# A change to a kernel

A Trainium2 kernel in Tile. Each change is traced through the code before it is run; then its result is given, and at the end why.

## The inputs

The reference program's inputs, by name, type and shape:

~~~text
x: float32 [4, 512, 288]
cond_1152: float32 [4, 288]
L0_cond_P: float32 [288, 64]
L0_cond_W: float32 [2016, 288]
L0_cond_b: float32 [2016]
L1_cond_W_qkv: float32 [288, 864]
L1_cond_b_qkv: float32 [864]
L1_cond_W_proj: float32 [288, 288]
L1_cond_b_proj: float32 [288]
L1_cond_W_fc1: float32 [288, 1152]
L1_cond_b_fc1: float32 [1152]
L1_cond_W_fc2: float32 [1152, 288]
L1_cond_b_fc2: float32 [288]
L1_cond_W_ada: float32 [288, 1728]
L1_cond_b_ada: float32 [1728]
L2_cond_w_qkv: float32 [288, 864]
L2_cond_b_qkv: float32 [864]
L2_cond_w_proj: float32 [288, 288]
L2_cond_b_proj: float32 [288]
L2_cond_qn_g: float32 [18]
L2_cond_qn_b: float32 [18]
L2_cond_kn_g: float32 [18]
L2_cond_kn_b: float32 [18]
L2_cond_w1: float32 [288, 1152]
L2_cond_b1: float32 [1152]
L2_cond_w2: float32 [1152, 288]
L2_cond_b2: float32 [288]
L2_cond_w_ada: float32 [288, 1728]
L2_cond_b_ada: float32 [1728]
L3_cond_w_adaln: float32 [288, 1728]
L3_cond_b_adaln: float32 [1728]
L3_cond_w_qkv: float32 [288, 864]
L3_cond_b_qkv: float32 [864]
L3_cond_w_proj: float32 [288, 288]
L3_cond_b_proj: float32 [288]
L3_cond_w_gate: float32 [288, 4]
L3_cond_w1: float32 [4, 288, 1152]
L3_cond_b1: float32 [4, 1152]
L3_cond_w2: float32 [4, 1152, 288]
L3_cond_b2: float32 [4, 288]
~~~

## The kernel

This version passes the check below. Parts that the changes do not touch are left out, as marked.

~~~python
import itertools
from contextlib import ExitStack
import concourse.bass as bass
import concourse.tile as tile
from concourse import mybir
from concourse._compat import with_exitstack
from concourse.masks import make_identity
F32 = mybir.dt.float32
U32 = mybir.dt.uint32
AF = mybir.ActivationFunctionType
ALU = mybir.AluOpType
AX = mybir.AxisListType
PSUM = bass.MemoryType.PSUM
B, T, C = 4, 512, 288
NT = 4
KC, KP = 3, 96
KW, TAIL, STRIPS = 2, 32, 3
H, HD, HS = 16, 18, 32
VS = HD + 1
NG = 4
HP = 7
QP = HP * HD
QK = 2 * C
NQ = -(-QK // QP)
NO = -(-C // QP)
LO = C - (NO - 1) * QP
FF = 1152
NF = FF // 128
NE = 4
D = 64
NSK = D * (D - 1) // 2
SQUARINGS = 16
ORDER = 10
SCALE = HD ** -0.5
TS = 256
TILES = (2 * B * T + NE * (TS - 1)) // TS
EARLY = 5
HI = B * T // 128
XW = KW * 128 + STRIPS * TAIL
DIAG = 1e-30
@with_exitstack
def cond_seq_kernel(ctx: ExitStack, tc: tile.TileContext, a: dict, out: bass.AP):
# ... lines 43 to 45 left out
        def __init__(self, engine):
            self.engine = engine
        def __getattr__(self, name):
            f = getattr(self.engine, name)
            def call(*args, **kw):
                ins = f(*args, **kw)
                return tc.keep_in_program_order(ins) if pinned[0] else ins
            return call
    vector, scalar = InOrder(nc.vector), InOrder(nc.scalar)
    matmul, transpose = InOrder(nc.tensor).matmul, InOrder(nc.tensor).transpose
    dma = nc.sync.dma_start
    ctx.enter_context(nc.allow_non_contiguous_dma(reason="small vectors and padded heads"))
    const = ctx.enter_context(tc.tile_pool(name="const", bufs=1))
    wattn = ctx.enter_context(tc.tile_pool(name="wattn", bufs=2))
    wmlp = ctx.enter_context(tc.tile_pool(name="wmlp", bufs=1))
    work = ctx.enter_context(tc.tile_pool(name="work", bufs=2))
    mods = ctx.enter_context(tc.tile_pool(name="mods", bufs=1))
    ps = ctx.enter_context(tc.tile_pool(name="ps", bufs=2, space=PSUM))
    blocks = ctx.enter_context(ExitStack())
    fixed = blocks.enter_context(tc.tile_pool(name="fixed", bufs=1))
    def pmm(name):
        return ps.tile([128, 512], F32, tag="mm", name=name, bufs=3)
    def pbig(name):
        return ps.tile([128, 2, 512], F32, tag="big", name=name)
    def pacc(name):
        return ps.tile([128, 512], F32, tag="acc", name=name, bufs=1)
    def row(v):
        return v.rearrange("(o n) -> o n", o=1)
    hT = [const.tile([128, KW + 1, T], F32, name=f"hT{i}") for i in range(2)]
# ... lines 75 to 79 left out
    for b in range(B):
        xb = const.tile([128, NT, C], F32, name=f"x{b}")
        nc.scalar.dma_start(xb, a["x"][b].rearrange("(p j) c -> p j c", j=NT))
        x.append(xb)
    ident = const.tile([128, 128], F32, name="ident")
    make_identity(nc, ident)
    ones = const.tile([1, 128], F32, name="ones")
    nc.gpsimd.memset(ones, 1.0)
    eps6 = const.tile([128, 1], F32, name="eps6")
    nc.gpsimd.memset(eps6, 1e-6)
    eps5 = const.tile([128, 1], F32, name="eps5")
    nc.gpsimd.memset(eps5, 1e-5)
    varsel = const.tile([QP, HP, HD], F32, name="varsel")
# ... lines 93 to 98 left out
    scol = const.tile([QP, NQ], F32, name="scol")
# ... lines 100 to 102 left out
    def two_rows(t, c0, c1, w):
        return bass.AP(tensor=t.tensor, offset=t.offset + c0, ap=[[c1 - c0, 2], [t.ap[0][0], t.shape[0]], [1, w]])
    def kk(k):
        return KP + 1 if k == KC - 1 else KP
    def strip(i):
        return slice(i * TAIL, (i + 1) * TAIL)
    WA, WM = [], []
    def load(t, src):
        tc.keep_in_program_order(dma(t, src))
    def load_features(t, src):
        load(t[:, 0:KW, :], src[0:KW * 128].rearrange("(k p) n -> p k n", p=128))
        for i in range(STRIPS):
            load(t[strip(i), KW, :], src[KW * 128:])
    def load_attn(l, w_qkv, b_qkv, w_proj, b_proj):
        w_qkv, b_qkv, w_proj, b_proj = a[w_qkv], a[b_qkv], a[w_proj], a[b_proj]
        wqk = wattn.tile([128, KW + 1, QK], F32, tag="wqk", name=f"wqk{l}")
        load_features(wqk, w_qkv[:, 0:QK])
        wv = wattn.tile([128, KW + 1, C], F32, tag="wv", name=f"wv{l}")
        load_features(wv, w_qkv[:, QK:])
        brow = wattn.tile([1, QK], F32, tag="brow", name=f"brow{l}", bufs=1)
        load(brow, row(b_qkv[0:QK]))
        wp = wattn.tile([QP, NO, C], F32, tag="wp", name=f"wp{l}")
        nc.gpsimd.memset(wp[0:64, NO - 1, :], 0.0)
        bv = wattn.tile([QP, NO, 64], F32, tag="bv", name=f"bv{l}", bufs=1)
# ... lines 127 to 132 left out
    def to_columns(name, r):
        p = pmm(f"p_{name}")
        for m in range(NQ):
            w = min(QP, QK - m * QP)
            matmul(p[0:w, m:m + 1], r[:, m * QP:m * QP + w], ones[:, 0:1], start=True, stop=True)
        t = const.tile([QP, NQ], F32, name=name)
        nc.gpsimd.memset(t, 0.0)
        scalar.copy(t[:, 0:NQ - 1], p[0:QP, 0:NQ - 1])
        scalar.copy(t[0:w, NQ - 1:NQ], p[0:w, NQ - 1:NQ])
        return t
    def center_heads(l):
        wqk, brow = WA[l][0], WA[l][3]
        parts = wqk[:, 0:KW, :], wqk[0:STRIPS * TAIL, KW:, :]
        for i, t in enumerate([w.rearrange("p k (h d) -> p (k h) d", d=HD) for w in parts]
                              + [brow.rearrange("p (h d) -> p h d", d=HD)]):
            m = wattn.tile([t.shape[0], t.shape[1], 1], F32, tag=f"wmean{i}", name=f"wmean{i}", bufs=1)
            nc.vector.tensor_reduce(m, t, AX.X, ALU.add)
            nc.gpsimd.tensor_scalar_mul(m, m, -1.0 / HD)
            nc.gpsimd.tensor_add(t, t, m.to_broadcast(list(t.shape)))
    def projection_bias(l):
        wqk, wv, wp, brow, bv = WA[l]
        p = pmm(f"p_bv{l}")
        for m in range(NO):
            r = slice(0, QP if m < NO - 1 else LO)
            matmul(p[0:64, :C], bv[r, m, :], wp[r, m, :], start=(m == 0), stop=(m == NO - 1))
        vector.tensor_add(wp[0:64, NO - 1, :], wp[0:64, NO - 1, :], p[0:64, :C])
    def head_biases(l):
        QB[l] = to_columns(f"qkb{l}", WA[l][3])
        if l != 1:
            vector.tensor_mul(QB[l], QB[l], scol)
    QB = {}
    def load_mlp(l, w1, b1, w2, pool=None):
        w1, b1, w2 = (a[v] if isinstance(v, str) else v for v in (w1, b1, w2))
        pool = pool or wmlp
        t1 = pool.tile([128, KW + 1, FF], F32, tag="w1", name=f"w1_{l}")
        load_features(t1, w1)
        t4 = pool.tile([128, NF], F32, tag="b1", name=f"b1_{l}")
        load(t4, b1.rearrange("(f p) -> p f", p=128))
        t2 = pool.tile([128, NF, C], F32, tag="w2", name=f"w2_{l}")
        load(t2, w2.rearrange("(f p) n -> p f n", p=128))
        return t1, t2, t4
    EW = (KW + 1) * FF + NF * C + NF + C
    vw, mw = VS * H + HS - VS, 4 * HS
    store = [fixed.tile([128, max(EW, 2 * NG * T + NT * (vw + i * 2 * mw))], F32, name=f"store{i}") for i in range(2)]
    Q = [t[:, 0:NG * T].rearrange("p (g t) -> p g t", t=T) for t in store]
    K = [t[:, NG * T:2 * NG * T].rearrange("p (g t) -> p g t", t=T) for t in store]
    VW = [t[:, 2 * NG * T:2 * NG * T + NT * vw].rearrange("p (j n) -> p j n", n=vw) for t in store]
    V = [t[:, :, 0:VS * H].rearrange("p j (h r) -> p j h r", r=VS) for t in VW]
    ms = 2 * NG * T + NT * vw
    M = [store[1][:, ms + i * NT * mw:ms + (i + 1) * NT * mw].rearrange("p (j h r) -> p j h r", h=4, r=HS) for i in range(2)]
    rb = fixed.tile([QP, NO, T], F32, name="rb")
    oc = fixed.tile([QP, NO, T], F32, name="oc")
    rows = ctx.enter_context(tc.tile_pool(name="rows", bufs=1, space=bass.MemoryType.DRAM))
    zero_row = rows.tile([4, NG * T], F32, name="zero_row")
    one_row = rows.tile([4, NG * T], F32, name="one_row")
    etab = rows.tile([NE * 128, EW], F32, name="etab")
    xtab = rows.tile([B * T, XW + C], F32, name="xtab")
    mrow = rows.tile([3, B, C], F32, name="mrow")
# ... lines 191 to 210 left out
    scT = const.tile([KP + 1, KC, B], F32, name="scT")
# ... lines 212 to 217 left out
    gtab = rows.tile([6 * B, C], F32, name="gtab")
    btab = rows.tile([2, B, C], F32, name="btab")
    md = mods.tile([128, C], F32, name="md")
    nc.gpsimd.memset(md, 0.0)
    was = {}
    def load_ada(n):
        w, bias = (("L1_cond_W_ada", "L1_cond_b_ada"), ("L2_cond_w_ada", "L2_cond_b_ada"),
                   ("L3_cond_w_adaln", "L3_cond_b_adaln"))[n // 2]
        wa = was[n] = borrow(n % 2, f"wa{n}", KP + 1, 3 * KC * C).rearrange("p (k n) -> p k n", k=KC)
        cols = slice(n % 2 * 3 * C, (n % 2 + 1) * 3 * C)
        load(wa[0:KP], a[w][:, cols].rearrange("(k p) n -> p k n", p=KP))
        load(wa[KP:KP + 1, KC - 1, :], row(a[bias][cols]))
    def borrow(i, name, p, n):
        shape, tag = (([128, KW + 1, FF], "w1"), ([128, NF, C], "w2"))[i]
        t = wmlp.tile(shape, F32, tag=tag, name=name)
        return t.rearrange("p k n -> p (k n)")[0:p, 0:n]
    def modulations(ns):
        for n in ns:
            l, half = divmod(n, 2)
            if half == 0:
                mt = mts[l] = const.tile([128, 4, KW + 1, B], F32, name=f"modT{l}")
                nc.gpsimd.memset(mt, 0.0)
            gr = mods.tile([B, C], F32, tag="gr", name=f"gr{n}")
            p = pmm(f"p_mod{n}")
            for k in range(KC):
                for s in range(3):
                    matmul(p[s * 32:s * 32 + B, :C], scT[0:kk(k), k, :],
                           was[n][0:kk(k), k, s * C:(s + 1) * C], start=(k == 0), stop=(k == KC - 1))
                yield 0.5
            for s in range(2):
                q = (2 * half + s) * 32
                scalar.copy(md[q:q + B], p[s * 32:s * 32 + B, :C])
            scalar.copy(gr, p[64:64 + B, :C])
            dma(gtab[n * B:(n + 1) * B], gr)
            if half and l < 2:
                br = mods.tile([B, C], F32, tag="br", name=f"br{l}")
                load(br, row(a[("L1_cond_b_fc2", "L2_cond_b2")[l]]).to_broadcast([B, C]))
                nc.gpsimd.tensor_mul(br, br, gr)
                dma(btab[l], br)
            if n == 5:
                dma(mrow.rearrange("s b c -> (s b) c")[0:B], md[64:64 + B])
                dma(mrow.rearrange("s b c -> (s b) c")[B:2 * B], md[96:96 + B])
                dma(mrow.rearrange("s b c -> (s b) c")[2 * B:], gr)
            if n + 2 < 6:
                load_ada(n + 2)
            if half:
                pt = pmm(f"p_modT{l}")
                for k in range(KW + 1):
                    w = 128 if k < KW else TAIL
                    transpose(pt[:w, k * 128:(k + 1) * 128], md[:, k * 128:k * 128 + w], ident)
                    for i in range(1 if k < KW else STRIPS):
                        scalar.copy(mts[l][i * TAIL:i * TAIL + w, :, k, :],
                                    pt[:w, k * 128:(k + 1) * 128].rearrange("p (s r) -> p s r", r=32)[:, :, :B])
                for s in (1, 3):
                    nc.gpsimd.tensor_scalar_add(mts[l][:, s], mts[l][:, s], 1.0)
                modT.append(mts[l])
                yield 0.6
    mts = {}
    def preload():
        tc.keep_in_program_order(nc.scalar.preload_act_table_set("natural_log_exp_and_others"))
    def to_featT(dst, b, src, scale, bias, strips):
        for k in range(KW + 1):
            p = pmm(f"p_t{b}_{k}")
            w = 128 if k < KW else TAIL
            for j in range(NT):
                transpose(p[:w, j * 128:(j + 1) * 128], src[j][:, k * 128:k * 128 + w], ident)
            for i in range(1 if k < KW else strips):
                r = slice(i * TAIL, i * TAIL + w)
                scalar.activation(dst[r, k, :], p[:w, :], AF.Identity, bias=bias[r, k, b:b + 1], scale=scale[r, k, b:b + 1])
            yield
    with tc.tile_pool(name="l0", bufs=1) as l0, tc.tile_pool(name="l0w", bufs=2) as l0w, \
            tc.tile_pool(name="scratch", bufs=1, space=bass.MemoryType.DRAM) as scratch:
        X = l0.tile([D, 2 * D], F32, name="X")
        At = l0.tile([D, C], F32, name="At")
        Wt = l0.tile([D, D], F32, name="Wt")
# ... lines 293 to 302 left out
        minus = l0.tile([D, D], F32, name="minus")
# ... lines 304 to 306 left out
        Fm = l0.tile([D, D], F32, name="Fm")
        Nm = l0.tile([D, D], F32, name="Nm")
        Rh = l0.tile([D, D], F32, name="Rh")
        Hs = l0.tile([D, D], F32, name="Hs")
        def to_all(name, i, src):
            p = pbig(name)[:D, 0, :src.shape[-1]]
            matmul(p, ident[:D, i:i + 1].to_broadcast([D, D]), src, start=True, stop=True)
            return p
        def gram_step(i):
            bc = to_all(f"g_bc{i}", i, X[:, i:i + D + 1])
            rn = l0w.tile([D, 1], F32, tag="rn", name=f"rn{i}")
            vector.reciprocal(rn, bc[:, 0:1])
            vector.scalar_tensor_tensor(Fm[:, i:i + 1], X[:, i:i + 1], rn, minus[:, i:i + 1], ALU.mult, ALU.mult)
            vector.scalar_tensor_tensor(X[:, i + 1:i + D + 1], bc[:, 1:], Fm[:, i:i + 1],
                                        X[:, i + 1:i + D + 1], ALU.mult, ALU.add)
            scalar.activation(Nm[:, i:i + 1], bc[:, 0:1], AF.Sqrt, scale=0.25)
            nc.gpsimd.tensor_mul(Rh[:, i:i + 1], Fm[:, i:i + 1], Nm[:, i:i + 1])
        def sign_step(i, bc):
            h = Hs[:, i:i + 1]
            vector.tensor_scalar(h, bc[:, 0:1], 0.0, 0.5, ALU.is_lt, ALU.subtract)
            if i == D - 1:
                return
            st = l0w.tile([D, 4], F32, tag="st", name=f"st{i}")
            den, rec, num, c = (st[:, n:n + 1] for n in range(4))
            vector.tensor_scalar(den, bc[:, 0:1], h, Nm[:, i:i + 1], ALU.mult, ALU.subtract)
            vector.scalar_tensor_tensor(num, Wt[:, i:i + 1], h, Rh[:, i:i + 1], ALU.mult, ALU.add)
            vector.reciprocal(rec, den)
            vector.scalar_tensor_tensor(c, num, rec, minus[:, i:i + 1], ALU.mult, ALU.mult)
            vector.scalar_tensor_tensor(Wt[:, i + 1:], bc[:, 1:], c, Wt[:, i + 1:], ALU.mult, ALU.add)
        def skew_and_exp():
            WT = [borrow(0, "WT0", KP, NSK + 1), borrow(1, "WT1", KP, NSK + 1),
                  l0.tile([KP + 1, NSK + 1], F32, name="WT2")]
# ... lines 339 to 343 left out
            for g in range(4):
                wr = l0w.tile([126, 4, C], F32, tag="wr", name=f"wr{g}")
# ... lines 346 to 366 left out
            vs = l0.tile([128, 504], F32, name="vs")
            vd = scratch.tile([B, NSK + 8], F32, name="vd")
# ... lines 369 to 372 left out
            up = l0.tile([D, B, D], F32, name="up")
# ... lines 374 to 391 left out
            S = l0.tile([128, 4, D], F32, name="S")
# ... lines 393 to 400 left out
            def products(name, left, right):
                p = pacc(name)
                for m in range(4):
                    for h in range(2):
                        r = slice(h * D, (h + 1) * D)
                        matmul(p[r, m * D:(m + 1) * D], left[r, (m + 2) % 4, :], right[r, m, :],
                                         start=True, stop=True)
                return p[:, :4 * D]
            E = S
            for n in range(ORDER, 1, -1):
                p = products(f"p_ser{n}", S, E)
                E = l0w.tile([128, 4, D], F32, tag="E", name=f"ser{n}")
# ... lines 413 to 415 left out
            for n in range(SQUARINGS):
                p = products(f"p_sq{n}", E, E)
                E2 = l0w.tile([128, 4, D], F32, tag="E", name=f"sq{n}")
# ... lines 419 to 422 left out
                E = E2
            Eb = l0.tile([D, B, D], F32, name="Eb")
# ... lines 425 to 430 left out
        QT = mods.tile([D, C], F32, name="QT")
        def project_P():
            for n in range(2):
                xT = []
                for b in (2 * n, 2 * n + 1):
                    t = wattn.tile([128, KW + 1, QK], F32, tag="wqk", name=f"xT{b}")
# ... lines 437 to 455 left out
        def first_modulations():
            while column[0] < 41:
                yield
            for _ in modulations(range(2)):
                yield
                yield
# ... lines 462 to 486 left out
        dg = l0.tile([D, 2], F32, name="dg")
        norm, sign4 = dg[:, 0:1], dg[:, 1:2]
        junk = l0.tile([D, D], F32, name="junk")
        pt = pmm("p_E")
        transpose(pt[:D, :D], X[:, D:], ident[:D, :D])
        Em = l0.tile([D, D], F32, name="Em")
# ... lines 493 to 502 left out
    def rotate(n):
        ts = []
        for h in range(2):
            p = pmm(f"p_RU{2 * n + h}")
            matmul(p[:D, :C], Es[:, 2 * n + h, :], QT, start=True, stop=True)
            t = work.tile([128, C], F32, tag="gated", name=f"RU{2 * n + h}", bufs=3)
            scalar.mul(t[:D], p[:D, :C], rnorm)
            ts.append(t)
        yield 0.6
        e = work.tile([128, C], F32, tag="gate", name=f"EU{n}")
        p = pmm(f"p_EU{n}")
        for h in range(2):
            matmul(p[h * D:(h + 1) * D, :C], XD, ts[h][:D], start=True, stop=True)
        scalar.copy(e, p[:, :C])
        yield 0.6
        for j in range(NT):
            ps = pmm(f"p_xr{2 * n}_{j}"), pacc(f"p_xr{2 * n + 1}_{j}")
            for h in range(2):
                r = slice(h * D, (h + 1) * D)
                matmul(ps[h][:, :C], zP[r, n, j * 128:(j + 1) * 128], e[r], start=True, stop=True)
            for h in range(2):
                xb = x[2 * n + h][:, j, :]
                vector.tensor_add(xb, ps[h][:, :C], xb)
            yield 0.6
    NB, LOOK = 3 * B, 10
    def normalize(l, part, b, after=None):
        xn = []
        mv = work.tile([128, NT, 2], F32, tag="mv", name=f"mv{l}_{part}_{b}")
        for j in range(NT):
            while after is not None and (after, j) not in done:
                yield False
            s6 = work.tile([128, 6], F32, tag="s6", name=f"s6_{l}_{part}_{b}_{j}", bufs=4)
            vector.bn_stats(s6, x[b][:, j, :])
            vector.bn_aggr(mv[:, j, :], s6)
            yield True
        r = work.tile([128, 2, NT], F32, tag="rstd", name=f"rstd{l}_{part}_{b}")
        y, t, var = r[:, 0, :], r[:, 1, :], mv[:, :, 1]
        scalar.activation(y, var, AF.Ln, bias=eps6)
        scalar.activation(y, y, AF.Exp, scale=-0.5)
        yield True
        vector.scalar_tensor_tensor(t, var, 1e-6, y, ALU.add, ALU.mult)
        vector.tensor_mul(t, t, y)
        vector.tensor_scalar(t, t, -0.5, 1.5, ALU.mult, ALU.add)
        vector.tensor_mul(y, y, t)
        yield True
        for j in range(NT):
            t = work.tile([128, C], F32, tag="xn", name=f"xn{l}_{part}_{b}_{j}", bufs=8)
            vector.tensor_scalar(t, x[b][:, j, :], mv[:, j, 0:1], y[:, j:j + 1], ALU.subtract, ALU.mult)
            xn.append(t)
            yield True
        XN[l, part, b] = xn
    XN, done = {}, set()
    def layernorm(l, part, b, dst, norm):
        for _ in norm:
            pass
        for _ in to_featT(dst, b, XN.pop((l, part, b)), modT[l][:, 2 * part + 1], modT[l][:, 2 * part], 2 + part):
            yield 0.6
    def load_gates(n):
        l, b = divmod(n, B)
        GT[n] = []
        for part in range(2 if l < 2 else 1):
            t = work.tile([128, C], F32, tag="gate", name=f"gate{l}_{part}_{b}")
            r = (2 * l + part) * B + b
            load(t, gtab[r:r + 1].to_broadcast([128, C]))
            GT[n].append(t)
        if l < 2:
            t = work.tile([128, C], F32, tag="gb", name=f"gb{l}_{b}", bufs=1)
            load(t, btab[l, b:b + 1].to_broadcast([128, C]))
            GT[n].append(t)
    GT = {}
    def add_gated(l, part, b, j, src, g):
        t = work.tile([128, C], F32, tag="gated", name=f"gated{l}_{part}_{b}_{j}", bufs=3)
        vector.tensor_mul(t, src, g)
        nc.gpsimd.tensor_add(x[b][:, j, :], x[b][:, j, :], t)
    def hidden(pool, tag, bufs, l, b, h, w1, b1, func, between=lambda: None):
        gs = []
        for f0 in range(0, NF, 3):
# ... lines 580 to 587 left out
            for i in range(3):
                f = f0 + i
                if f % 2 == 0:
                    t = pool.tile([128, 2, T], F32, tag=tag, name=f"hid{l}_{b}_{f}", bufs=bufs)
# ... lines 592 to 596 left out
    def mlp_out(l, b, j, gs, w2):
        p = pmm(f"p_y{l}_{b}_{j}")
        for f in range(NF):
            matmul(p[:, :C], gs[f][:, j * 128:(j + 1) * 128], w2[:, f, :], start=(f == 0), stop=(f == NF - 1))
        return p[:, :C]
    def gather(t, tab, i):
        tc.keep_in_program_order(nc.gpsimd.indirect_dma_start(t, None, tab, bass.IndirectOffsetOnAxis(ap=i, axis=0)))
    def gather_weights(t):
        gather(store[t % 2][:, 0:EW], etab, widx[:, t:t + 1])
    def expert_tile(w):
        t1, t2, t3, t4 = 0, (KW + 1) * FF, (KW + 1) * FF + NF * C, (KW + 1) * FF + NF * C + NF
        return (w[:, t1:t2].rearrange("p (k n) -> p k n", n=FF), w[:, t2:t3].rearrange("p (f c) -> p f c", c=C),
                w[:, t3:t4], w[:, t4:t4 + C])
    def fill_table(part):
        e, part = divmod(part, 2)
        t1, t2, t3, t4 = expert_tile(etab[e * 128:(e + 1) * 128])
        w1 = a["L3_cond_w1"][e]
        if part == 0:
            for k in range(KW):
                load(t1[:, k], w1[k * 128:(k + 1) * 128])
            for i in range(128 // TAIL):
                load(t1[strip(i), KW], w1[KW * 128:])
        else:
            load(t2, a["L3_cond_w2"][e].rearrange("(f p) c -> p f c", p=128))
            load(t3, a["L3_cond_b1"][e].rearrange("(f p) -> p f", p=128))
            load(t4, row(a["L3_cond_b2"][e]).to_broadcast([128, C]))
    def wide(t, shape):
        return t.to_broadcast(shape)
    R = {}
    def prepare_routes():
        arena, at = borrow(0, "arena", 128, (KW + 1) * FF), [0]
        def tl(name, *dims):
            n = 1
            for d in dims:
                n *= d
            t = arena[:, at[0]:at[0] + n]
            at[0] += n
            names = [f"d{i}" for i in range(len(dims))]
            if len(dims) > 1:
                t = t.rearrange(f"p ({' '.join(names)}) -> p {' '.join(names)}", **{k: d for k, d in zip(names[1:], dims[1:])})
            R[name] = t
            return t
        def iota(t, base, pattern, mult):
            nc.gpsimd.iota(t, pattern=pattern, base=base, channel_multiplier=mult, allow_small_or_imprecise_dtypes=True)
# ... lines 641 to 677 left out
        tl("full", NE)
        nc.gpsimd.memset(tl("count", B * NT + 1, NE)[:, 0:1], 0.0)
        tl("table", 128)
        for name, dims in (("mods", (2, C)), ("gt", (NT, NE, NE)), ("gte", (NT, NE, NE)), ("lg", (NT, NE)),
                           ("rank", (NT, NE)), ("m", (NT, NE)), ("mx", (NT, 1)), ("pos", (NT * NE,)),
                           ("above", (NT * NE, HI + 1)), ("lo", (NT * NE,)), ("hw", (NT * NE, 2, HI))):
            tl(name, *dims)
        for b in range(B):
            load(xtab[b * T:(b + 1) * T, XW:], mrow[2, b:b + 1].to_broadcast([T, C]))
    def load_mods(b):
        for i in range(2):
            load(R["mods"][:, i], mrow[i, b:b + 1].to_broadcast([128, C]))
        nc.gpsimd.tensor_scalar_add(R["mods"][:, 1], R["mods"][:, 1], 1.0)
    def route(b):
        l, n16, h = 2, NT * NE, hT[1]
        held = pacc if b >= 2 else pmm
        xn = XN.pop((l, 1, b))
        shift, scale = R["mods"][:, 0], R["mods"][:, 1]
        for j in range(NT):
            vector.tensor_mul(xn[j], xn[j], scale)
            (nc.gpsimd if b < B - 1 else vector).tensor_add(xn[j], xn[j], shift)
            rows_j = xtab[b * T:(b + 1) * T].rearrange("(p j) c -> p j c", j=NT)[:, j]
            dma(rows_j[:, 0:C], xn[j])
            dma(rows_j[:, C:XW].rearrange("p (i t) -> p i t", t=TAIL),
                wide(xn[j][:, C - TAIL:].rearrange("p (o t) -> p o t", o=1), [128, STRIPS - 1, TAIL]))
            yield 0.6 if j < NT - 1 else 1.2
        for k in range(KW + 1):
            p = pmm(f"p_r{b}_{k}")
            w = 128 if k < KW else TAIL
            for j in range(NT):
                transpose(p[:w, j * 128:(j + 1) * 128], xn[j][:, k * 128:k * 128 + w], ident)
            scalar.copy(h[:w, k], p[:w])
            yield 0.8 if k < KW else 1.0
        load(out[b].rearrange("(p j) c -> p j c", j=NT), x[b])
        p = held(f"p_logit{b}")
        for j in range(NT):
# ... lines 714 to 719 left out
        lg, rank, m, gt, ge, mx = (R[n] for n in ("lg", "rank", "m", "gt", "gte", "mx"))
# ... lines 721 to 782 left out
    def place(late):
# ... lines 784 to 786 left out
        small = work.tile([128, C], F32, tag="xn", name=f"places{late}", bufs=8)
# ... lines 788 to 824 left out
        vector.tensor_scalar(t2, t0, float(HI), None, ALU.add)
        vector.scalar_tensor_tensor(t1, mine[:, 2:3], 2.0, R["room" if late else "high"], ALU.mult, ALU.is_le)
        vector.scalar_tensor_tensor(t0, t1, 1000.0, t0, ALU.mult, ALU.add)
        vector.scalar_tensor_tensor(t1, mine[:, 1:2], 2.0, R["high"], ALU.mult, ALU.is_gt)
        vector.scalar_tensor_tensor(t0, t1, 1000.0, t0, ALU.mult, ALU.add)
        sel = work.tile([128, C], F32, tag="xn", name=f"sel{late}", bufs=8)[:, 0:3 * ns].rearrange("p (s n) -> p s n", n=ns)
        for i, (t, w) in enumerate(((t0, "isid"), (t0, "isw"), (t2, "isid3"))):
            vector.tensor_scalar(sel[:, i], iota128[:, 0:ns], t, R[w], ALU.is_equal, ALU.mult)
        if late:
            vector.tensor_add(sel[:, 0], sel[:, 0], sel[:, 2])
        yield 1.2
        p = held(f"p_sel{late}")
        matmul(p[:, 0:2 * ns], R["table"], sel[:, 0:2].rearrange("p s n -> p (s n)"), start=True, stop=True)
        vector.tensor_tensor(past, wide(iota128[:, 0:nt].rearrange("p (t o) -> p t o", o=1), [128, nt, NE - 1]),
                             wide(base[:, 1:].rearrange("p (o e) -> p o e", o=1), [128, nt, NE - 1]), ALU.is_ge)
        vector.tensor_reduce(et.rearrange("p (t o) -> p t o", o=1), past, AX.X, ALU.add)
        vector.tensor_scalar(et, et, 128.0, R["part"], ALU.mult, ALU.add)
        t = EARLY if late else 0
        vector.tensor_scalar(widx[:, t:t + nt], et, 0.25, None, ALU.add)
        yield 1.2
        vector.tensor_scalar(idx[:, 2 * t:2 * t + ns], p[:, 0:ns], 0.25, None, ALU.add)
        scalar.copy(wt[:, 2 * t:2 * t + ns], p[:, ns:2 * ns])
        yield 0.3
    idx = const.tile([128, 2 * TILES], U32, name="idx")
    wt = const.tile([128, 2 * TILES], F32, name="wt")
    widx = const.tile([128, TILES], U32, name="widx")
    scratch = ctx.enter_context(tc.tile_pool(name="sums", bufs=2, space=bass.MemoryType.DRAM))
    with tc.tile_pool(name="attn", bufs=2) as at:
        gains = []
        def head_norms():
            for n, name in enumerate(("n_g", "n_b")):
                r = at.tile([1, 2, HD], F32, tag="r18", name=f"r{name}")
                for s, w in enumerate(("L2_cond_q", "L2_cond_k")):
                    load(r[:, s, :], row(a[w + name]))
                nc.gpsimd.tensor_scalar_mul(r[:, 0, :], r[:, 0, :], SCALE)
                t = at.tile([128, 2, T], F32, tag="e", name=f"rr{name}", bufs=6)[0:1].rearrange("p s n -> p (s n)")[:, 0:QK]
                for s in range(2):
                    nc.gpsimd.tensor_copy(t[:, s * C:(s + 1) * C].rearrange("p (h d) -> p h d", d=HD),
                                          r[:, s:s + 1, :].to_broadcast([1, H, HD]))
                gains.append(to_columns(f"q{name}", t))
        def project(n, norm):
            l, b = divmod(n, B)
            wqk, wv = WA[l][:2]
            h = hT[0]
            yield from layernorm(l, 0, b, h, norm)
            qd = scratch.tile([2 * H, HD, T], F32, tag="qd", name=f"qd{n}")
            flat = qd.rearrange("h d t -> (h d) t")
            def qk_job(m):
# ... lines 873 to 875 left out
                def evict():
                    bias = QB[l][0:w, m:m + 1]
                    t = at.tile([QP, T], F32, tag="stage", name=f"stage{n}_{m}", bufs=3)[0:w]
                    if l != 1:
                        scalar.activation(t, p[0:w], AF.Identity, bias=bias, scale=scol[0:w, m:m + 1])
                    else:
                        tmp = at.tile([128, 2, T], F32, tag="e", name=f"tmp{n}_{m}", bufs=6)
                        sq, rs = tmp[0:w, 0, :], tmp[0:w, 1, :]
                        scalar.activation(sq, p[0:w], AF.Square, bias=bias)
                        vector.tensor_scalar(t, p[0:w], bias, None, ALU.add)
                        yield 0.0
                        pv = pmm(f"p_var{n}_{m}")
                        matmul(pv[0:w], varsel.rearrange("p h d -> p (h d)")[0:w, 0:w], sq, start=True, stop=True)
                        scalar.activation(rs, pv[0:w], AF.Ln, bias=eps5[0:w])
                        scalar.activation(rs, rs, AF.Exp, scale=-0.5)
                        yield 0.86
                        vector.scalar_tensor_tensor(t, t, gains[0][0:w, m:m + 1], rs, ALU.mult, ALU.mult)
                        nc.gpsimd.tensor_scalar(t, t, gains[1][0:w, m:m + 1], None, ALU.add)
                    dma(flat[cols], t)
                return p[0:w], 0.86, lambda k, r: (wqk[r, k, cols], h[r, k, :]), evict
            def v_job(j):
                p = pmm(f"p_v{n}_{j}")
                def evict():
                    vector.tensor_copy(V[n % 2][:, j, :, 0:HD], p[:, :C].rearrange("p (h d) -> p h d", d=HD))
                    yield from ()
                return p[:, :C], 0.49, lambda k, r: (h[r, k, j * 128:(j + 1) * 128], wv[r, k, :]), evict
            jobs = [(qk_job, m) for m in range(NQ)] + [(v_job, j) for j in range(NT)]
            for i in range(0, len(jobs), 2):
                pair = []
                for job, arg in jobs[i:i + 2]:
                    p, cost, operands, evict = job(arg)
                    for k in range(KW):
                        matmul(p, *operands(k, slice(0, 128)), start=(k == 0), stop=False)
                        yield cost
                    pair.append((p, operands, evict))
                for q, (p, operands, evict) in enumerate(pair):
                    matmul(p, *operands(KW, strip(q)), start=False, stop=True)
                later = [e for e in [evict() for p, operands, evict in pair] if next(e, None) is not None]
                yield 0.95
                for e in later:
                    yield from e
                if i <= NQ - 1 < i + 2:
                    src = qd.rearrange("(s g i) d t -> s i d g t", s=2, i=4)
                    for s, t in enumerate((Q[n % 2], K[n % 2])):
                        for q in range(4):
                            dma(t[q * HS:q * HS + HD], src[s, q])
                    for q in range(4):
                        dma(Q[n % 2][q * HS + HD:q * HS + VS], zero_row[q:q + 1].rearrange("a (g t) -> a g t", t=T))
                    there.add(n)
                    yield None
        def maxima(G, step):
            n, g = divmod(G, NG)
            j, hp = divmod(step, 2)
            p = pbig(f"p_s{G}_{step}")
            for i in range(2):
                r = slice((2 * hp + i) * HS, (2 * hp + i + 1) * HS)
                matmul(p[:, i, :], Q[n % 2][r, g, j * 128:(j + 1) * 128], K[n % 2][r, g, :], start=True, stop=True)
            vector.tensor_reduce(M[G % 2][:, j, 2 * hp:2 * hp + 2, HD:HD + 1], p, AX.X, ALU.max)
        def take_maxima(G):
            n, g = divmod(G, NG)
            p = pmm(f"p_m{G}")
            for j in range(NT):
                transpose(p[:, j * 128:(j + 1) * 128], M[G % 2][:, j].rearrange("p h r -> p (h r)"), ident)
            vector.tensor_sub(Q[n % 2][:, g, :], Q[n % 2][:, g, :], p)
        def weigh(G, step):
            n, g = divmod(G, NG)
            c, hp = step // 2, 1 - step % 2
            p = pbig(f"p_st{G}_{step}")
            for i in range(2):
                r = slice((2 * hp + i) * HS, (2 * hp + i + 1) * HS)
                matmul(p[:, i, :], K[n % 2][r, g, c * 128:(c + 1) * 128], Q[n % 2][r, g, :], start=True, stop=True)
            e = at.tile([128, 2, T], F32, tag="e", name=f"e{G}_{step}", bufs=6)
            scalar.activation(e, p, AF.Exp)
            return e
        def sum_values(G, po, c, es):
            n, g = divmod(G, NG)
            for h in range(4):
                v = (4 * g + h) * VS
                matmul(po[h * HS:(h + 1) * HS, :], VW[n % 2][:, c, v:v + HS], es[1 - h // 2][:, h % 2, :],
                                 start=(c == 0), stop=(c == NT - 1))
        def invert(n):
            sd, od = S.pop(n)
            r = fixed.tile([128, 64], F32, tag="sums", name=f"sums{n}")
# ... lines 959 to 964 left out
            rd = scratch.tile([H, T], F32, tag="rd", name=f"rd{n}")
            dma(rd.rearrange("h (q c) -> (h q) c", c=64), r)
            rd2 = scratch.tile([H, HD, T], F32, tag="rd2", name=f"rd2{n}")
# ... lines 968 to 990 left out
        def mlp(n):
            l, b = divmod(n, B)
            w1, w2, b1 = WM[l]
            gt, gb = GT.pop(n)[1:]
            for j in range(NT):
                vector.tensor_add(x[b][:, j, :], gb, x[b][:, j, :])
            gs = hidden(at, "e", 6, l, b, hT[1], w1, b1, (AF.Gelu_apprx_tanh, AF.Gelu)[l], give_values)
            preload()
            for j in range(NT):
                add_gated(l, 1, b, j, mlp_out(l, b, j, gs, w2), gt)
        def attend(n, fill, total, norms):
            left = 0.0
            for step in range(8 * NG):
                g, s = divmod(step, 8)
                G = NG * n + g
                ahead, mstep = divmod(8 * G + s + LOOK, 8)
                if ahead < NG * NB:
                    while ahead // NG not in there:
                        next(fill)
                    maxima(ahead, mstep)
                E.append(weigh(G, s))
                if s == 8 - 2 and G + 1 < NG * NB:
                    take_maxima(G + 1)
                if s % 2 == 0:
                    give_values()
                left += total / (8 * NG) + (0.5 if s % 2 else -0.5)
                next(norms, None)
                while left > 0:
                    cost = next(fill, "end")
                    if cost == "end":
                        break
                    left -= cost or 0.0
                if s % 2:
                    ready.append((G, s // 2))
            for _ in fill:
                pass
            for _ in norms:
                pass
        def give_values():
# ... lines 1030 to 1036 left out
            if c == NT - 1:
                t = at.tile([128, T], F32, tag="o", name=f"o{G}", bufs=3)
                scalar.copy(t, PO[0])
                n, g = divmod(G, NG)
                if g == 0:
                    S[n] = (scratch.tile([H, T], F32, tag="sd", name=f"sd{n}"),
                            scratch.tile([H, HD, T], F32, tag="od", name=f"od{n}"))
                dma(S[n][0][4 * g:4 * g + 4, :], t.rearrange("(h r) c -> h r c", r=HS)[:, HD])
                for h in range(4):
                    dma(S[n][1][4 * g + h], t[h * HS:h * HS + HD])
        def at_steps(gen, order):
            for c in order:
                if c == "I":
                    next(gen, None)
                yield c == "I"
        def first_ready(gens):
            while gens:
                for g in list(gens):
                    did = next(g, None)
                    if did:
                        break
                    if did is None:
                        gens.remove(g)
                yield
        def until_none(gen):
            for cost in gen:
                if cost is None:
                    return
                yield cost
        def routed(norm, b):
            load_mods(b)
            for _ in norm:
                pass
            yield from route(b)
        first = [hT[0].rearrange("p k t -> p (k t)")[:, h * (XW + C):(h + 1) * (XW + C)] for h in range(2)]
        E, ready, PO, S, there, norms = [], [], [None], {}, set(), {}
        for _ in rotate(0):
            pass
# ... lines 1075 to 1093 left out
        for n in range(NB):
# ... lines 1095 to 1100 left out
            if n == 2 or n == B + 2:
                if l == 0:
                    center_heads(1)
            if n + 1 < NB:
                new = project(n + 1, norm)
                fill.append(until_none(new))
                total += 15.3 + (4.5 if (n + 1) // B == 1 else 0.0)
            if n:
                load_gates(n - 1)
                inverse = invert(n - 1)
                side.append(at_steps(inverse, "..I..I.....III"))
                fill.append(finish(n - 1, inverse))
                total += 6.4
            if n + 1 < NB:
                fill.append(new)
                total += 5.7
            if n and last[0] < 2:
                norm2 = normalize(last[0], 1, last[1], n - 1)
                side.append(norm2)
                fill.append(layernorm(last[0], 1, last[1], hT[1], norm2))
                total += 1.8
            if n == NB - 3:
                prepare_routes()
            for r in {NB - 2: (0, 1), NB - 1: (2,)}.get(n, ()):
                norms[r] = normalize(2, 1, r, 2 * B + r)
                side.append(norms[r])
            if n == NB - 2:
                fill.append(routed(norms[0], 0))
                total += 18.0
            if n == NB - 1:
                fill = [routed(norms[1], 1), fill[0], place(0)]
                total += 22.0
            if n == 0:
                fill.append(modulations(range(2, 6)))
                total += 7.2
                projection_bias(0)
            if n + 2 < NB:
                norm = normalize((n + 2) // B, 0, (n + 2) % B)
                side.append(norm)
            if 2 <= n < 2 + 2 * NE:
                fill_table(n - 2)
            attend(n, itertools.chain(*fill), total, first_ready(side))
            if n == NB - 1:
                for h in range(2):
                    gather(first[h], xtab[0:2 * T], idx[:, h:h + 1])
                gather_weights(0)
                load_mods(B - 2)
            if n == 2 or n == B + 2:
                projection_bias(l + 1)
                head_biases(l + 1)
# ... lines 1151 to 1158 left out
        give_values()
        load_gates(NB - 1)
        last_inverse = invert(NB - 1)
        next(last_inverse)
        last_finish = finish(NB - 1, last_inverse)
    with tc.tile_pool(name="moe", bufs=1) as pool, tc.tile_pool(name="moe2", bufs=2) as pool2:
        out_rows = out.rearrange("b t c -> (b t) c")
        def slot(gen):
            for cost in gen:
                if cost >= 1.0:
                    return True
        def rest():
            norm = normalize(2, 1, B - 1, NB - 1)
            third = route(B - 2)
            for c in "BBIBBBIBBB":
                if c == "I":
                    next(last_inverse, None)
                else:
                    slot(third)
                    yield
            for _ in third:
                pass
            load_mods(B - 1)
            while slot(last_finish):
                next(norm, None)
                yield
            for _ in norm:
                pass
            yield
            for gen in (route(B - 1), place(1)):
                while slot(gen):
                    yield
        XG, HT = {}, {}
        def gather_tokens(t, hs=range(2)):
            for h in hs:
                g = XG[t, h] = pool2.tile([128, XW + C], F32, tag="xg", name=f"xg{t}_{h}", bufs=5)
                gather(g, xtab if t >= EARLY else xtab[0:2 * T], idx[:, 2 * t + h:2 * t + h + 1])
        def tokens_T(t):
            h = HT[t] = pool2.tile([128, KW + 1, TS], F32, tag="hTe", name=f"hTe{t}")
            p, q = pmm(f"p_te{t}"), pmm(f"p_tf{t}")
            for i in range(2):
                cols = slice(i * 128, (i + 1) * 128)
                for k in range(KW):
                    transpose(p[:, k * TS + i * 128:k * TS + (i + 1) * 128], XG[t, i][:, k * 128:(k + 1) * 128], ident)
                transpose(q[:XW - KW * 128, cols], XG[t, i][:, KW * 128:XW], ident)
            vector.tensor_copy(h[:, 0:KW].rearrange("p k n -> p (k n)"), p)
            scalar.copy(h[:XW - KW * 128, KW], q[:XW - KW * 128, :TS])
        def tile_pieces(t):
            w1, w2, b1, b2 = expert_tile(store[t % 2])
            h = HT.pop(t)
            g = pool2.tile([128, NF, TS], F32, tag="hid", name=f"hide{t}")
# ... lines 1210 to 1228 left out
            for i in range(2):
# ... lines 1230 to 1232 left out
                y = work.tile([128, C], F32, tag="gated", name=f"ye{t}_{i}", bufs=3)
                n = 2 * t + i
                vector.tensor_add(y, p[:, :C], b2)
                vector.scalar_tensor_tensor(y, y, wt[:, n:n + 1], XG.pop((t, i))[:, XW:], ALU.mult, ALU.mult)
                ys.append((y, n))
                if t + 2 < TILES and t + 2 != EARLY and i == 0:
                    gather_tokens(t + 2, [1])
                if i:
                    if t + 2 < TILES:
                        if t + 2 == EARLY:
                            for _ in others:
                                pass
                            gather_tokens(t + 2)
                        gather_weights(t + 2)
                    for y, n in ys:
                        tc.keep_in_program_order(nc.gpsimd.indirect_dma_start(
                            out_rows if t >= EARLY else out_rows[0:2 * T],
                            bass.IndirectOffsetOnAxis(ap=idx[:, n:n + 1], axis=0), y, None, compute_op=ALU.add))
                yield
        others = rest()
        for h in range(2):
            XG[0, h] = first[h]
        gather_tokens(1)
        gather_weights(1)
        next(others)
        tokens_T(0)
# ... lines 1259 to 1261 left out
_INS = ['x', 'cond_1152', 'L0_cond_P', 'L0_cond_W', 'L0_cond_b',
# ... lines 1263 to 1269 left out
_OUTS = [((4, 512, 288), 'float32')]
def kernel(**inputs):
# ... lines 1272 to 1278 left out
    for name in _INS:
        v = _np.ascontiguousarray(inputs[name])
        arrays[f"in_{name}_dram"] = v
        args[name] = nc.dram_tensor(f"in_{name}_dram", v.shape, _mybir.dt.from_np(v.dtype), kind="ExternalInput").ap()
    outs = []
    for i, (shape, dtype) in enumerate(_OUTS):
        dt = _mybir.dt.from_np(_np.dtype(dtype))
        outs.append(nc.dram_tensor(f"out_{i}_dram", shape, dt, kind="ExternalOutput").ap())
# ... lines 1287 to 1291 left out
~~~

## The check

Each version is built for the chip and then run in the instruction-level simulator with its race detector on. The run must end, and the outputs must be finite and agree with the reference within bounds. A version can fail by a data race, a semaphore race, a deadlock, NaN or inf, wrong values, a read of memory that it has not written, or a refusal by the build. The simulator fills memory that was never written with NaN and refuses most reads of bytes that still belong to an earlier tile. Tile gives a tile its slot at its first write; tiles of one tag take their slots in the order in which the code first writes them, while other ready work may be reordered; a deadlock over slots is found when the kernel is built.

## Change 1, to the kernel above

~~~diff
--- before.py
+++ after.py
@@ -255,8 +255,10 @@
                 nc.gpsimd.tensor_mul(br, br, gr)
                 dma(btab[l], br)
             if n == 5:
+                sr = mods.tile([B, C], F32, tag="br", name="sr")
+                scalar.activation(sr, p[32:32 + B, :C], AF.Copy, bias=1.0)
                 dma(mrow.rearrange("s b c -> (s b) c")[0:B], md[64:64 + B])
-                dma(mrow.rearrange("s b c -> (s b) c")[B:2 * B], md[96:96 + B])
+                dma(mrow.rearrange("s b c -> (s b) c")[B:2 * B], sr)
                 dma(mrow.rearrange("s b c -> (s b) c")[2 * B:], gr)
             if n + 2 < 6:
                 load_ada(n + 2)
@@ -678,7 +680,7 @@
         tl("full", NE)
         nc.gpsimd.memset(tl("count", B * NT + 1, NE)[:, 0:1], 0.0)
         tl("table", 128)
-        for name, dims in (("mods", (2, C)), ("gt", (NT, NE, NE)), ("gte", (NT, NE, NE)), ("lg", (NT, NE)),
+        for name, dims in (("mods", (2, 2, C)), ("gt", (NT, NE, NE)), ("gte", (NT, NE, NE)), ("lg", (NT, NE)),
                            ("rank", (NT, NE)), ("m", (NT, NE)), ("mx", (NT, 1)), ("pos", (NT * NE,)),
                            ("above", (NT * NE, HI + 1)), ("lo", (NT * NE,)), ("hw", (NT * NE, 2, HI))):
             tl(name, *dims)
@@ -686,13 +688,12 @@
             load(xtab[b * T:(b + 1) * T, XW:], mrow[2, b:b + 1].to_broadcast([T, C]))
     def load_mods(b):
         for i in range(2):
-            load(R["mods"][:, i], mrow[i, b:b + 1].to_broadcast([128, C]))
-        nc.gpsimd.tensor_scalar_add(R["mods"][:, 1], R["mods"][:, 1], 1.0)
+            load(R["mods"][:, b % 2, i], mrow[i, b:b + 1].to_broadcast([128, C]))
     def route(b):
         l, n16, h = 2, NT * NE, hT[1]
         held = pacc if b >= 2 else pmm
         xn = XN.pop((l, 1, b))
-        shift, scale = R["mods"][:, 0], R["mods"][:, 1]
+        shift, scale = R["mods"][:, b % 2, 0], R["mods"][:, b % 2, 1]
         for j in range(NT):
             vector.tensor_mul(xn[j], xn[j], scale)
             (nc.gpsimd if b < B - 1 else vector).tensor_add(xn[j], xn[j], shift)
@@ -844,7 +845,12 @@
         yield 1.2
         vector.tensor_scalar(idx[:, 2 * t:2 * t + ns], p[:, 0:ns], 0.25, None, ALU.add)
         scalar.copy(wt[:, 2 * t:2 * t + ns], p[:, ns:2 * ns])
+        if not late:
+            for h in range(2):
+                gather(first[h], xtab[0:2 * T], idx[:, h:h + 1])
+            gather_weights(0)
         yield 0.3
+    first = [hT[0].rearrange("p k t -> p (k t)")[:, h * (XW + C):(h + 1) * (XW + C)] for h in range(2)]
     idx = const.tile([128, 2 * TILES], U32, name="idx")
     wt = const.tile([128, 2 * TILES], F32, name="wt")
     widx = const.tile([128, TILES], U32, name="widx")
@@ -896,10 +902,12 @@
             def v_job(j):
                 p = pmm(f"p_v{n}_{j}")
                 def evict():
-                    vector.tensor_copy(V[n % 2][:, j, :, 0:HD], p[:, :C].rearrange("p (h d) -> p h d", d=HD))
+                    (scalar.copy if j % 2 else vector.tensor_copy)(
+                        V[n % 2][:, j, :, 0:HD], p[:, :C].rearrange("p (h d) -> p h d", d=HD))
                     yield from ()
                 return p[:, :C], 0.49, lambda k, r: (h[r, k, j * 128:(j + 1) * 128], wv[r, k, :]), evict
             jobs = [(qk_job, m) for m in range(NQ)] + [(v_job, j) for j in range(NT)]
+            later = []
             for i in range(0, len(jobs), 2):
                 pair = []
                 for job, arg in jobs[i:i + 2]:
@@ -908,13 +916,16 @@
                         matmul(p, *operands(k, slice(0, 128)), start=(k == 0), stop=False)
                         yield cost
                     pair.append((p, operands, evict))
+                for e in later:
+                    yield from e
                 for q, (p, operands, evict) in enumerate(pair):
                     matmul(p, *operands(KW, strip(q)), start=False, stop=True)
                 later = [e for e in [evict() for p, operands, evict in pair] if next(e, None) is not None]
                 yield 0.95
-                for e in later:
-                    yield from e
                 if i <= NQ - 1 < i + 2:
+                    for e in later:
+                        yield from e
+                    later = []
                     src = qd.rearrange("(s g i) d t -> s i d g t", s=2, i=4)
                     for s, t in enumerate((Q[n % 2], K[n % 2])):
                         for q in range(4):
@@ -1064,11 +1075,9 @@
                     return
                 yield cost
         def routed(norm, b):
-            load_mods(b)
             for _ in norm:
                 pass
             yield from route(b)
-        first = [hT[0].rearrange("p k t -> p (k t)")[:, h * (XW + C):(h + 1) * (XW + C)] for h in range(2)]
         E, ready, PO, S, there, norms = [], [], [None], {}, set(), {}
         for _ in rotate(0):
             pass
@@ -1121,6 +1130,8 @@
                 total += 1.8
             if n == NB - 3:
                 prepare_routes()
+                load_mods(0)
+                load_mods(1)
             for r in {NB - 2: (0, 1), NB - 1: (2,)}.get(n, ()):
                 norms[r] = normalize(2, 1, r, 2 * B + r)
                 side.append(norms[r])
@@ -1128,8 +1139,9 @@
                 fill.append(routed(norms[0], 0))
                 total += 18.0
             if n == NB - 1:
-                fill = [routed(norms[1], 1), fill[0], place(0)]
-                total += 22.0
+                fill = [routed(norms[1], 1), place(0), fill[0]]
+                load_mods(2)
+                total += 26.0
             if n == 0:
                 fill.append(modulations(range(2, 6)))
                 total += 7.2
@@ -1140,11 +1152,6 @@
             if 2 <= n < 2 + 2 * NE:
                 fill_table(n - 2)
             attend(n, itertools.chain(*fill), total, first_ready(side))
-            if n == NB - 1:
-                for h in range(2):
-                    gather(first[h], xtab[0:2 * T], idx[:, h:h + 1])
-                gather_weights(0)
-                load_mods(B - 2)
             if n == 2 or n == B + 2:
                 projection_bias(l + 1)
                 head_biases(l + 1)
@@ -1178,7 +1185,6 @@
                     yield
             for _ in third:
                 pass
-            load_mods(B - 1)
             while slot(last_finish):
                 next(norm, None)
                 yield
@@ -1249,6 +1255,7 @@
                             out_rows if t >= EARLY else out_rows[0:2 * T],
                             bass.IndirectOffsetOnAxis(ap=idx[:, n:n + 1], axis=0), y, None, compute_op=ALU.add))
                 yield
+        load_mods(B - 1)
         others = rest()
         for h in range(2):
             XG[0, h] = first[h]
~~~

### Trace

1. The hunks, in order.
   - modulations, n == 5: new tile `sr` [4, 288] in `mods`, tag "br"; ScalarE reads `p[32:36]` with bias 1.0, and `mrow[1]` comes from it.
   - prepare_routes: `mods` grows from (2, C) to (2, 2, C).
   - load_mods and route: slot `b % 2`, with the GpSimd +1 removed.
   - place(0): two token gathers and `gather_weights(0)` move in. `first` is defined earlier.
   - project: odd v_jobs evict on ScalarE, and the `later` evictions move behind the next pair's k matmuls.
   - routed, main loop, rest: load_mods moves to n = 9 (0 and 1), n = 11 (2) and before `rest()` (3). The fill order at n = 11 becomes route 1, place, finish.

2. `sr`. At n = 5, half = 1 and s = 1 used to copy `p[32:36]` to `md[96:100]`. The new activation reads the same rows and adds 1.0, so `mrow[1]` holds 1 + scale. Input at partition 32 and output at 0 matches the shape of `scalar.copy(gr, p[64:64 + B, :C])`. Both memories are open to ScalarE, and the fp32 bias is an immediate. Tag "br" has one slot. Its earlier holders, br0 and br1, end with `dma(btab[l], br)` at n = 1 and 3, and `if half and l < 2` allocates none at n = 5. `modT[2]` still comes from `md`, which is still written.

3. Is 1 + scale applied exactly once? `mrow[1]` is read only by `load_mods` among the printed lines, and its `tensor_scalar_add` is gone. `mrow[2]` still comes from `gr`. Applied once.

4. Arena size. The arena has 3 * 1152 = 3456 floats. Printed entries: full 4, count 17 * 4 = 68, table 128, mods now 1152, gt and gte 64 each, lg, rank, m, pos and lo 16 each, mx 4, above 16 * 17 = 272, hw 512. That is 200 + 2148 = 2348, leaving 1108 floats for left-out lines 641 to 677. The named remainder (iota, isid, isw, part, high and others) cannot be summed, so this stays open without evidence of overflow. The (2, 2, C) form goes through the same rearrange as the three-dimensional `hw`.

5. Mods slots in trace order. At n = 9: slot 0 holds b = 0, slot 1 holds b = 1. route(0) is traced wholly inside attend(10), whose `for _ in fill: pass` drains it. load_mods(2) at n = 11 then overwrites slot 0 after those readers in trace order, so the tracked dependency makes the DMA wait. load_mods(3) overwrites slot 1 after route(1), drained in attend(11). route(2) reads slot 0 and route(3) slot 1, as loaded. The `mrow` source was written in attend(0).

6. Can the pinned sync loads stall for ever? load_mods(0) at n = 9 waits for the arena slot, taken from `w1`. `prepare_routes()` writes the arena just before, so the load adds no wait on anything traced later. load_mods(2) waits on route(0)'s vector multiplies and GpSimd adds, also traced earlier.

7. Gathers inside place(0). Their index columns are `idx[:, 0:2]`, written by the `tensor_scalar` a few lines above with t = 0. Source `xtab[0:2 * T]` needs b = 0 and 1: both routes are traced before place(0), since fill is now [routed 1, place, finish], and the tail columns were loaded in prepare_routes. Destination: 2 * 640 = 1280 floats of `hT[0]`'s 1536. Its last printed reader is project(11), drained in attend(10); route writes `hT[1]`. The write follows its readers.

8. `gather_weights(0)` writes `store[0][:, 0:6345]` while attention 11 runs. Block 11 uses `Q[1]`, `K[1]` and `VW[1]`, and both `M` views are cut from `store[1]`. Could a late sum_values of block 10 still be untraced? `ready` receives a pair on odd steps and give_values is called on even steps, while place starts only after all of route(1); the backlog is about one pair, though part of give_values is not printed. `etab` was filled at n = 2 to 9, and `widx` column 0 is written earlier in place. The bytes are free.

9. Does moving finish(10) behind place starve anything? norms[2] waits for `(10, j) in done`, and meanwhile yields False, which first_ready skips. place's "xn" tiles now precede the four of b = 2. Eight slots hold four of b = 1, released by route(1), so `small` and `sel` fit, and so do the four that follow. After fill drains, finish is complete and `for _ in norms` ends.

10. project pairs. NQ = 5 and there are 9 jobs: i = 0 (q0, q1), 2 (q2, q3), 4 (q4, v0), 6 (v1, v2), 8 (v3). For l = 1, the evictions of q0 and q1 pause at `yield 0.0` after both reads of their `p`. At i = 2 the tiles p2 and p3 open and take two "mm" slots; then `pv` takes the third, is read by Ln before its yield, and frees it for the next `pv` or for a `p_m`. Neither needs p2 or p3 closed. Allocation is from the free pool, not strict rotation, so the cycle does not arise.

11. Other tags held longer. Paused evictions keep two "e" tiles. Attention has about three live (two of the ready pair and the new one), 5 of 6. "stage" has two of three held, and flushing precedes new evictions. The open accumulations sit in other banks than `pv`, so no `first_mm` clears them.

12. Is any eviction lost? At i = 4 q2 and q3 flush before the strips, q4 flushes inside `if i <= NQ - 1 < i + 2`, before the Q and K DMAs read `qd`. The v evictions run at their first next and return None, so `later` is empty after i = 8. until_none stops only at the `yield None` after the flush; the inner yields are 0.0 and 0.86.

13. ScalarE v eviction: a PSUM read and an fp32 SBUF write of [128, 16, 18] are legal, and it touches the same bytes as before. Neighbouring VectorE evictions read other "mm" banks.

14. Weighing. The riskiest access is the early weight gather into `store[0]`, closed by `M = [store[1]...` and the block-11 parity. The deferred `pv` allocation comes next, closed by the third "mm" slot. The unsummed arena remains a build risk. No fault follows from the printed lines, so the forecast is a pass.

Verdict before the run: it passes the check (chance of passing: 78 in 100).

### Result

The version passed the check.

## Why change 1 passed

A near version produced NaN or inf:

~~~text
NonfiniteError: qd4_4407 has 9216 nan elements, 25%
~~~

From that version to this one:

~~~diff
--- before.py
+++ after.py
@@ -924,4 +924,7 @@
                 yield 0.95
                 if i <= NQ - 1 < i + 2:
+                    for e in later:
+                        yield from e
+                    later = []
                     src = qd.rearrange("(s g i) d t -> s i d g t", s=2, i=4)
                     for s, t in enumerate((Q[n % 2], K[n % 2])):
~~~

The change holds back the paused evictions of q0 to q3 until after the next pair's `k` matmuls. It could most easily have broken where `qd` is read back. For l = 1 `evict` stops at `yield 0.0`, and its `dma(flat[cols], t)` is traced only when the generator is resumed. The pair at i = 4 is (q4, v0). Right after it come the DMAs from `src` into `Q` and `K`. The second `for e in later: yield from e`, inside `if i <= NQ - 1 < i + 2`, traces q4's write before those reads. Tile orders a read after a write only if the write is traced first.

The near version lacks exactly these lines, so q4's write waits for the pair at i = 6. Block m = 4 covers rows 504 to 575 of `flat`, which are heads 28 to 31: s = 1, g = 3, i = 0 to 3. Each `src[1, q]` has 18 * 4 * 512 = 36864 elements, and one missing head is 18 * 512 = 9216 of them. That is the message's 9216 and 25%. n = 4 is the first block with l = 1. For l = 0 `evict` never yields, so the write is already traced. The rule on tracing comes from the way Tile records dependencies, and the count comes from the code and the message.

On a chip. No chip run of this version is shown, and a pass in the simulator leaves that open.

The trace in hindsight. The forecast was right. Step 12 decided it: "q4 flushes inside `if i <= NQ - 1 < i + 2`, before the Q and K DMAs read `qd`". The near run confirms that this flush is needed. Step 14 nevertheless ranked the weight gather into `store[0]` and the `pv` allocation as riskiest and did not name the flush.

The arena sum recounts to 2348 of 3456 floats, and `EW` to 6345. The pass settles the doubt of step 4 about the arena and those of steps 9 to 11 about the "mm", "e", "stage" and "xn" slots, and in the simulator that of step 8 about the backlog. Steps 4, 8 and 9 rested partly on left-out lines of prepare_routes, give_values and place.

To carry over. When a generator's remainder, which holds a write, is moved later in a software pipeline, check for each reader of that buffer that every pending generator is resumed before the read is traced, the last block before the reader included.
